# A change to a kernel

A Trainium2 kernel in raw Bass. Each change is traced through the code before it is run; then its result is given, and at the end why.

## The inputs

From the reference program:

~~~python
kernel_name = 'mk_xattn_ffn_d2_seqx_r4_843b65'
~~~

The reference program's inputs, by name, type and shape:

~~~text
x: float32 [2, 512, 256]
ctx_1024: float32 [2, 1024, 256]
fside_Bx16xSxS2_0: float32 [2, 16, 512, 1024]
fside_SxS2_0: float32 [512, 1024]
mask_1x1xSxS2_bk1: bool [1, 1, 512, 1024]
mask_BxS2_bf0: bool [2, 1024]
L0_xattn_Wq: float32 [256, 256]
L0_xattn_bq: float32 [256]
L0_xattn_Wk: float32 [256, 256]
L0_xattn_bk: float32 [256]
L0_xattn_Wv: float32 [256, 256]
L0_xattn_bv: float32 [256]
L0_xattn_Wo: float32 [256, 256]
L0_xattn_bo: float32 [256]
L0_ffn_router_w: float32 [256, 8]
L0_ffn_w0_kernel: float32 [8, 256, 1368]
L0_ffn_w1_kernel: float32 [8, 256, 1368]
L0_ffn_wo_kernel: float32 [8, 1368, 256]
L1_xattn_Wq: float32 [256, 256]
L1_xattn_bq: float32 [256]
L1_xattn_Wk: float32 [256, 256]
L1_xattn_bk: float32 [256]
L1_xattn_Wv: float32 [256, 256]
L1_xattn_bv: float32 [256]
L1_xattn_Wo: float32 [256, 256]
L1_xattn_bo: float32 [256]
L1_ffn_conf_w: float32 [8, 256]
L1_ffn_conf_b: float32 [8]
L1_ffn_gate_w: float32 [8, 1024, 256]
L1_ffn_up_w: float32 [8, 1024, 256]
L1_ffn_down_w: float32 [8, 256, 1024]
L1_ffn_wealth: float32 [8]
~~~

## The kernel

This version passes the check below. Parts that the changes do not touch are left out, as marked.

~~~python
from contextlib import ExitStack, contextmanager
import concourse.bass as bass
from concourse import mybir
F32 = mybir.dt.float32
BF16 = mybir.dt.bfloat16
U8 = mybir.dt.uint8
U32 = mybir.dt.uint32
I32 = mybir.dt.int32
ALU = mybir.AluOpType
ACT = mybir.ActivationFunctionType
AX = mybir.AxisListType
P = 128
# ... lines 13 to 20 left out
NG = NH // HG
# ... lines 22 to 38 left out
NU = NG * B
# ... lines 40 to 122 left out
def row_plan(before):
    after = [(u, j) for u in range(1, NU) for j in range(32)]
    plan = {(-1, 0): after[:before]}
    at = before
    for u in range(NU):
# ... lines 128 to 141 left out
class RowRing:
    BANKS = 3
    def __init__(self, pr, c, l, m, first, plan):
# ... lines 145 to 157 left out
        for u in range(NU):
            for kt in range(KT):
                order += [("job", *x) for x in plan[u, kt][:3]]
                if u + 1 < NU and kt in TURN_AT:
# ... lines 162 to 166 left out
    def free(self, pe, *x):
        n = self.place[x] - self.BANKS
        if n >= 0:
# ... lines 170 to 172 left out
            elif u == 0:
# ... lines 174 to 240 left out
    def written(self, pe, u, c2):
        if u:
            pe.wait_ge(self.rows_in[c2], 16 * u)
        elif self.first == 0:
# ... lines 245 to 280 left out
def opening(pr, m):
    nc, t = pr.nc, pr.t
    with pr.stage() as c:
# ... lines 284 to 335 left out
        with nc.Block(no_gpsimd_drain=True) as block:
# ... lines 337 to 438 left out
            def _(pe):
                def cell(n, ks=range(DT)):
                    kind, dt, ch = cells[n]
                    w, src = (wk, ctxT) if kind == "k" else (wq, pr.yT)
                    for k in ks:
                        if k == 0:
# ... lines 445 to 452 left out
                            elif n >= NA + 3:
# ... lines 454 to 469 left out
                def value(n):
                    if n < 2:
                        pe.wait_ge(s_yT, 3 + n)
                    elif n < OWN + 2:
# ... lines 474 to 992 left out
def attend(pr, l, m):
    nc, t = pr.nc, pr.t
    with pr.stage() as c:
# ... lines 996 to 1003 left out
        st_ready, exp_done, pv_done = (pr.sem(f"{x}{l}") for x in ("st_ready", "exp_done", "pv_done"))
# ... lines 1005 to 1011 left out
        def unbiased(u, kt, h):
            if u == NU - 1 and kt == KT - 1:
                return False
            return h < (1 if l == 1 and u < NU - 1 and kt % 2 else 2)
        if l == 1:
# ... lines 1017 to 1019 left out
            raw_ready, raw_done, summed, first_exp, second_sum = (
                pr.sem(x) for x in ("raw_ready", "raw_done", "summed", "first_exp", "second_sum"))
            ask = Queries(pr, c, m, prob, row.ps, st_ps)
            ahead = RouterAhead(pr, c, 1, m, row.junk, row.ps[:, 2], o_ps[:, 0, 64:72], o_ps[:, 0])
        with nc.Block(no_gpsimd_drain=True) as block:
            @block.sync
            def _(sp):
# ... lines 1027 to 1038 left out
                for u in range(NU - 1):
                    if u >= 1 and u + 3 < NU:
# ... lines 1041 to 1045 left out
                if l == 0:
                    sp.wait_ge(st_ready, (NU - 1) * 16)
                    sp.dma_start(pr.late_ctx(), t["ctxT"].rearrange("(t p) n -> p t n", p=P)).then_inc(pr.late_in, 16)
                    sp.wait_ge(pv_done, 2 + (NU - 1) * KT)
# ... lines 1050 to 1052 left out
            def _(pool):
# ... lines 1054 to 1060 left out
                    if l == 0 and b == 1:
                        bias = m.bv[:, own].rearrange("p (h d) -> p h d", h=HG).unsqueeze(1).broadcast_to([P, KT, HG, DH])
                        nc.gpsimd.tensor_tensor(V[b][:, :, :, 0:DH], src, bias, ALU.add).then_inc(v_copied, 1)
                    else:
                        nc.gpsimd.tensor_copy(V[b][:, :, :, 0:DH], src).then_inc(v_copied, 1)
                if l == 1:
                    ask.pool(pool)
                    row.fill(pool)
                    ahead.spread(pool)
                    def add_bias(n):
                        pool.wait_ge(v_read, 4 * n + 4)
                        nc.gpsimd.tensor_tensor(m.vals[:, 4 * n:4 * n + 4], m.vals[:, 4 * n:4 * n + 4],
                                                m.bv[:].unsqueeze(1).broadcast_to([P, 4, D]),
                                                ALU.add).then_inc(v_sum, 1)
                    pool.wait_ge(m.ctx_in, 48)
                    add_bias(0)
                    add_bias(1)
                    row.cut(pool, 0, 0, 0)
                    values(0, 0, 0)
                    add_bias(2)
                    row.cut(pool, 0, 0, 1)
                    add_bias(3)
                    pool.wait_ge(ask.norm.s_rstd, 5)
                    ahead.deviation(pool, ask.norm.var, ask.norm.rstd)
                    ahead.finish(pool, 1)
                else:
                    values(0, 0, 0)
                def keep(u, kt):
                    pool.wait_ge(exp_done, u * 16 + kt * 2 + 3)
                    if u == 0:
                        pool.wait_ge(keep_made, kt + 1)
                    passed(pool, pool_step)
                    pair = prob[:, kt % 2, 0:2].bitcast(I32)
                    nc.gpsimd.tensor_tensor(pair, pair, keep_cols[:, kt].unsqueeze(1).broadcast_to([P, 2, SQ]),
                                            ALU.mult).then_inc(kept, 1)
                def add_mask(u, kt):
                    n = u * KT + kt
                    pool.wait_ge(m.cols_in[kt // 4], 16)
                    pool.wait_ge(raw_done, n + 1)
                    passed(pool, pool_step)
                    one = prob[:, n % 2, 0]
                    nc.gpsimd.tensor_tensor(one, one, m.cols[kt // 4][:, kt % 4], ALU.add).then_inc(summed, 1)
                for u in range(NU - 1):
                    if l == 0:
                        for kt in range(KT):
                            keep(u, kt)
                            if kt == 0:
                                values(u + 1, *divmod(u + 1, B))
                            if kt == (1 if u else 2):
                                row.cut(pool, u + 1, (u + 1) % B, 0)
                            if kt == (4 if u else 5):
                                row.cut(pool, u + 1, (u + 1) % B, 1)
                    else:
                        for kt in range(KT):
                            add_mask(u, kt)
                            if kt == 0:
                                values(u + 1, *divmod(u + 1, B))
                            if kt == (1 if u else 2):
                                row.cut(pool, u + 1, (u + 1) % B, 0)
                            if kt == (4 if u else 5):
                                row.cut(pool, u + 1, (u + 1) % B, 1)
                pool.wait_ge(m.wo_in, 16)
                nc.gpsimd.tensor_tensor(pr.x[:], pr.x[:], m.bo[:].unsqueeze(1).broadcast_to([P, NT, D]),
                                        ALU.add).then_inc(x_bias, 1)
                pool.wait_ge(x_bias, 1)
                if l == 0:
                    raw, wk = pr.late_wk()
                    pool.wait_ge(pr.late_in, 64)
                    nc.gpsimd.tensor_copy(by_inner(wk), by_head(raw)).then_inc(x_bias, 1)
                    pool.wait_ge(x_bias, 2)
            @block.tensor
            def _(pe):
                pe.sem_inc(pv_done, 2)
                def head_scores(u, kt, h):
                    i, b = divmod(u, B)
                    n, last = u * KT + kt, u == NU - 1 and kt > 0
                    if last and h == 0:
                        pe.wait_ge(masked, kt)
                    elif last and h == 2:
                        pe.wait_ge(exp_done, 2 * n + 1)
# ... lines 1141 to 1146 stand in the diff
                        row.written(pe, u, h // 2)
                    alone = unbiased(u, kt, h)
                    mm = narrow(pe, st_ps[:, h], stack(K[b], ROWS, i % 2, h, slice(kt * P, (kt + 1) * P)),
                                stack(Q[b], ROWS, i % 2, h, slice(0, SQ)), start=True, stop=alone)
                    if alone and h == 1:
                        mm.then_inc(st_ready, 1)
                    elif alone and l == 1 and u < NU - 1:
                        mm.then_inc(raw_ready, 1)
                def head_bias(kt, h):
                    if l == 0:
                        mm = narrow(pe, st_ps[:, h], pr.ident_bf, m.bias_hi[:, kt], start=False, stop=True)
                    else:
                        for j in range(4):
                            mm = pe.matmul(st_ps[32 * j:32 * j + 32, h], pr.ident3[:], m.bias3[:, j, kt],
                                           start=False, stop=True)
                    if h % 2:
                        mm.then_inc(st_ready, 1)
                def weigh(u, kt):
                    pe.wait_ge(exp_done, u * 16 + 2 * kt + 4)
                    if u < NU - 1:
                        pe.wait_ge(first_exp if l else kept, u * KT + kt + 1)
                    if kt == 0:
                        pe.wait_ge(evac_done, u + 2)
                        pe.wait_ge(v_copied, u + 1)
                    for h in range(HG):
                        mm = pe.matmul(o_ps[32 * h:32 * h + 32, 0], V[u % B][:, kt, h], prob[:, kt % 2, h],
                                       start=(kt == 0), stop=(kt == KT - 1))
                    mm.then_inc(pv_done, 1)
                def value(n):
                    if n >= 4:
                        pe.wait_ge(v_read, n - 3)
                    else:
                        pe.wait_ge(ask.hi_done, n + 1)
                    for k in range(DT):
                        mm = pe.matmul(st_ps[:, n % 4, 0:D], m.ctx[:, k, n * P:(n + 1) * P], m.wv[:, k],
                                       start=(k == 0), stop=(k == DT - 1))
                    mm.then_inc(v_ready, 1)
                def stay_warm(n):
                    for _ in range(n):
                        pe.matmul(o_ps[:, 0, 0:D], pr.ident[:], pr.x[:, 0], start=True, stop=True)
                if l == 1:
                    stay_warm(8)
                    ask.tensor(pe, ahead)
                    ahead.old_part(pe, range(NT), ahead.out_ps)
                    ahead.new_part(pe)
                    pe.wait_ge(ask.norm.s_yT, NT // 2)
                    for _ in range(3):
                        pe.matmul(row.ps[:, 2, 0:D], pr.ident[:], pr.x[:, 0], start=True, stop=True)
                pe.wait_ge(load[0], 16 * N_DMA)
                if l == 0:
                    pe.sem_inc(row.ready, 32 + len(plan[-1, 0]))
                    pe.wait_ge(load[1], 16 * N_DMA)
                else:
                    pe.wait_ge(m.pad_in, 16 * B)
                    pe.wait_ge(m.ctx_in, 48)
                    for n in range(B * KT):
                        row.scores(pe, [(0, 2 * n), (0, 2 * n + 1)])
                        value(n)
                        if n == 12:
                            row.turn(pe, 0, 0)
                    pe.wait_ge(ahead.out_done, 3)
                    stay_warm(4)
                    row.turn(pe, 0, 1)
                    pe.wait_ge(load[1], 16 * N_DMA)
                    pe.wait_ge(m.bias3_in, 48)
                    pe.wait_ge(v_read, B * KT)
                def step(u, kt):
                    jobs = plan[u, kt]
                    for v, j in jobs:
                        if j == 0:
                            pe.wait_ge(load[v % B], (v // B + 1) * (16 * N_DMA))
                    if l == 0:
                        for h in range(HG):
                            head_scores(u, kt, h)
                            if not unbiased(u, kt, h):
                                head_bias(kt, h)
                            if h:
                                row.scores(pe, jobs[h - 1:h])
                    else:
                        head_scores(u, kt, 0)
                        row.scores(pe, jobs[:1])
                        head_scores(u, kt, 1)
                        head_scores(u, kt, 2)
                        row.scores(pe, jobs[1:2])
                        head_scores(u, kt, 3)
                        row.scores(pe, jobs[2:3])
                        for h in range(HG):
                            if not unbiased(u, kt, h):
                                head_bias(kt, h)
                    if u + 1 < NU and kt in TURN_AT:
                        row.turn(pe, u + 1, TURN_AT.index(kt))
                    if kt or u:
                        weigh(*divmod(u * KT + kt - 1, KT))
                    row.scores(pe, jobs[3:])
                for u in range(NU):
                    for kt in range(KT):
                        step(u, kt)
                weigh(NU - 1, KT - 1)
            @block.scalar
            def _(act):
                act.sem_inc(exp_done, 2)
                act.sem_inc(evac_done, 2)
                if l == 1:
                    ask.scalar(act)
                    nc.scalar.activation(m.warm[:], pr.desc[:], ACT.Exp)
                    ahead.store_new(act)
                    ahead.store_old(act, range(NT), ahead.out_ps, 1)
                    for n in range(B * KT):
                        act.wait_ge(v_ready, n + 1)
                        nc.scalar.activation(m.vals[:, n], st_ps[:, n % 4, 0:D], ACT.Copy).then_inc(v_read, 1)
                        if n == 13:
                            row.write(act, 0, 0)
                    row.write(act, 0, 1)
                    act.wait_ge(ask.lo_done, ask.NQ)
                def make_keep(kt):
                    nc.scalar.activation(keep_cols[:, kt], m.mask_cols[:, kt].bitcast(U8), ACT.Copy,
                                         bias=1.0, scale=-1.0).then_inc(keep_made, 1)
                if l == 0:
                    make_keep(0)
                def evacuate(u):
                    i, b = divmod(u, B)
                    act.wait_ge(pv_done, u * 8 + KT + 2)
                    nc.scalar.activation(m.out[:, i, b], o_ps[:, 0], ACT.Copy).then_inc(evac_done, 1)
                def exps(n, hp):
                    act.wait_ge(st_ready, 2 * n + hp + 1)
                    nc.scalar.activation(prob[:, n % 2, 2 * hp:2 * hp + 2], st_ps[:, 2 * hp:2 * hp + 2],
                                         ACT.Exp).then_inc(exp_done, 1)
                def raw_out(n):
                    act.wait_ge(raw_ready, n + 1)
                    nc.scalar.activation(prob[:, n % 2, 0], st_ps[:, 0], ACT.Copy).then_inc(raw_done, 1)
                def first_head(n):
                    act.wait_ge(summed, n + 1)
                    nc.scalar.activation(prob[:, n % 2, 0], prob[:, n % 2, 0], ACT.Exp).then_inc(first_exp, 1)
                def second_head(n):
                    if n % 2 == 0:
                        act.wait_ge(second_sum, n // 2 + 1)
                        src = prob[:, n % 2, 1]
                    else:
                        act.wait_ge(st_ready, 2 * n + 1)
                        src = st_ps[:, 1]
                    nc.scalar.activation(prob[:, n % 2, 1], src, ACT.Exp).then_inc(exp_done, 1)
                def exps_masked(n, kt):
                    act.wait_ge(masked, kt + 1)
                    nc.scalar.activation(prob[:, n % 2, 0:2], prob[:, n % 2, 0:2], ACT.Exp).then_inc(exp_done, 1)
                for u in range(NU):
                    for kt in range(KT):
                        n = u * KT + kt
                        act.wait_ge(pv_done, n + 1)
                        if l == 1 and u < NU - 1:
# ... lines 1296 to 1303 stand in the diff
                            exps(n, 1)
                            exps_masked(n, kt)
                        else:
                            exps(n, 0)
                            exps(n, 1)
                        if l == 0 and u == 0 and kt + 1 < KT:
                            make_keep(kt + 1)
                        if kt == 0 and u:
                            evacuate(u - 1)
                        if u + 1 < NU and kt in TURN_AT:
                            row.keep_lines(act, u + 1, TURN_AT.index(kt))
                evacuate(NU - 1)
            @block.vector
            def _(dve):
                if l == 0:
                    dve.sem_inc(row.done, 32 + len(plan[-1, 0]))
                else:
                    ask.vector(dve, ahead)
                    dve.wait_ge(m.rows_in, 16)
                    row.maxima(dve, [(0, j) for j in range(32)])
                def second_mask(u, kt):
                    n = u * KT + kt
                    dve.wait_ge(m.cols_in[kt // 4], 16)
                    dve.wait_ge(st_ready, 2 * n + 1)
                    dve.wait_ge(pv_done, n + 1)
                    nc.vector.tensor_tensor(prob[:, n % 2, 1], st_ps[:, 1], m.cols[kt // 4][:, kt % 4],
                                            ALU.add).then_inc(second_sum, 1)
                for u in range(NU):
                    for kt in range(KT):
                        row.maxima(dve, plan[u, kt][:1])
                        if l == 1 and u < NU - 1 and kt % 2 == 0:
                            second_mask(u, kt)
                        row.maxima(dve, plan[u, kt][1:])
                for kt in range(KT - 1):
                    n = (NU - 1) * KT + kt
                    dve.wait_ge(st_ready, 2 * n + 1)
                    dve.wait_ge(pv_done, n + 1)
                    if l == 1:
                        dve.wait_ge(m.cols_in[kt // 4], 16)
                    mask = m.cols[kt // 4][:, kt % 4] if l else m.bias_hi[:, kt]
                    nc.vector.tensor_tensor(prob[:, kt % 2, 0:2], st_ps[:, 0:2],
                                            mask.unsqueeze(1).broadcast_to([P, 2, SQ]), ALU.add).then_inc(masked, 1)
def project(pr, c, l, m):
    nc = pr.nc
    sums = pr.sb(c, f"sums{l}", [P, 2, NH], F32)
    rec = pr.sb(c, f"rec{l}", [P, 2, NH], F32)
    o = pr.sb(c, f"o_tok{l}", [P, 2, D], F32)
    oT = pr.sb(c, f"o_T{l}", [P, 2, DT, P], F32)
    o_ps = pr.banks(c, f"o_tok_ps{l}", 3)
    t_ps = pr.banks(c, f"o_T_ps{l}", 2)
    y_ps = pr.banks(c, f"y_ps{l}", 2)
    o_ready, sum_done, rec_done, o_done = (pr.sem(f"{x}{l}") for x in ("o_ready", "sum_done", "rec_done", "o_done"))
    t_ready, t_done, y_ready, x_done = (pr.sem(f"{x}{l}") for x in ("t_ready", "t_done", "y_ready", "x_done"))
    lw_done = pr.sem(f"lw_done{l}")
    with nc.Block(no_gpsimd_drain=True) as block:
        if l == 1:
            @block.sync
            def _(sp):
                out = pr.t["out"].rearrange("(t p) d -> p t d", p=P)
                for n in range(X_PARTS):
                    at = slice(n * NT // X_PARTS, (n + 1) * NT // X_PARTS)
                    sp.wait_ge(x_done, at.stop)
                    sp.dma_start(out[:, at], pr.x[:, at]).then_inc(pr.x_saved, 16)
        @block.tensor
        def _(pe):
            def to_tokens(i):
                b, q = divmod(i, QT)
                if i >= 3:
                    pe.wait_ge(o_done, i - 2)
                for g in range(NG):
                    mm = pe.transpose(o_ps[:, i % 3, g * P:(g + 1) * P], m.out[:, g, b, q * P:(q + 1) * P], pr.ident[:])
                mm.then_inc(o_ready, 1)
            def back(i):
                pe.wait_ge(o_done, i + 1)
                if i >= 2:
                    pe.wait_ge(t_done, i - 1)
                for k in range(DT):
                    mm = pe.transpose(t_ps[:, i % 2, k * P:(k + 1) * P], o[:, i % 2, k * P:(k + 1) * P], pr.ident[:])
                mm.then_inc(t_ready, 1)
            def output(i):
# ... lines 1384 to 1819 left out
def moe_top2(pr):
    nc, t = pr.nc, pr.t
    with pr.stage() as c:
# ... lines 1823 to 1874 left out
        b_step, c_done, r_ready, diff_done, exp_done, i_ready = (
# ... lines 1876 to 1896 left out
        with nc.Block(no_gpsimd_drain=True) as block:
# ... lines 1898 to 1979 left out
            def _(pe):
# ... lines 1981 to 1993 left out
                for n in range(2 * NT):
                    if n == 0:
                        pe.wait_ge(own_row, 1)
                    elif n >= OWN:
# ... lines 1998 to 2046 left out
            def _(act):
# ... lines 2048 to 2064 left out
                nc.scalar.activation(low[:], low[:], ACT.Exp).then_inc(exp_done, 1)
# ... lines 2066 to 2070 left out
            def _(dve):
# ... lines 2072 to 2143 left out
                dve.wait_ge(exp_done, 1)
# ... lines 2145 to 2258 left out
~~~

## The check

Each version is built for the chip and then run in the instruction-level simulator with its race detector on. The run must end, and the outputs must be finite and agree with the reference within bounds. A version can fail by a data race, a semaphore race, a deadlock, NaN or inf, wrong values, a read of memory that it has not written, or a refusal by the build. The simulator fills memory that was never written with NaN and refuses most reads of bytes that still belong to an earlier tile. The race detector takes semaphore waits and drains, with what follows from them, as order. Queue order serves between TensorE's matmuls and transposes, except in the row-tile case below; on another engine it does not order a compute instruction's write after an earlier compute instruction's read, whatever the distance. It also counts as data races, when nothing orders them, two engines on one PSUM bank and 32-partition quadrant, reads included; two matmuls from different row tiles of one tiling mode into one bank and quadrant; and two Pool instructions in which different Q7 cores both read or both write the same 16 partitions, the cores being counted from each operand's start partition. A wait on an engine's compute instruction covers its earlier compute instructions. Most reads of SBUF or PSUM bytes last written under another tensor's name are refused, padding included.

## Change 1, to the kernel above

~~~diff
--- before.py
+++ after.py
@@ -1141,6 +1141,10 @@
                     elif l == 1 and h == 0:
                         if n:
                             pe.wait_ge(raw_done, n)
+                    elif l == 1 and h == 1 and n % 2:
+                        pe.wait_ge(second_sum, n // 2 + 1)
+                    elif l == 1 and h == 2 and n % 2:
+                        pe.wait_ge(exp_done, 2 * n + 1)
                     elif h == (l, 2)[h // 2]:
                         pe.wait_ge(exp_done, 2 * n + h // 2 + 1)
                     if kt == 0 and h % 2 == 0:
@@ -1296,8 +1300,11 @@
                             raw_out(n)
                             if n:
                                 first_head(n - 1)
-                            second_head(n)
+                            if n % 2:
+                                second_head(n)
                             exps(n, 1)
+                            if n % 2 == 0:
+                                second_head(n)
                         elif u == NU - 1 and kt < KT - 1:
                             if l == 1 and kt == 0:
                                 first_head(n - 1)
~~~

### Trace

1. Hunk 1 (PE, `head_scores`): two new `elif` branches for l == 1 and odd n. Head 1 waits on `second_sum` ≥ n//2+1 and head 2 on `exp_done` ≥ 2n+1, both ahead of the general branch `h == (l, 2)[h // 2]`. They guard `st_ps[:, 1]` and `st_ps[:, 2]`. Hunk 2 (ACT, l == 1, u < NU-1): `second_head(n)` stays before `exps(n, 1)` for odd n and moves after it for even n. That touches `prob[:, n % 2]`, `st_ps[:, 2:4]` and `exp_done`. No operand, shape or allocation is new.

2. `exp_done` arithmetic after hunk 2. `act.sem_inc(exp_done, 2)` starts it at 2, with two increments per n.
   - n = 0: `exps(0, 1)` gives 3, `second_head(0)` gives 4.
   - n = 1: `second_head(1)` gives 5, `exps(1, 1)` gives 6.
   - n = 2: `exps` gives 7, `second_head` gives 8.

   In general, after an even n the value 2n+3 means heads 2 and 3 are out of PSUM; after an odd n it means head 1 is. All these increments come from ACT, so no mixture of engines can meet a wait.

3. Does head 2 still wait for the right read? For n = 1 the new branch waits for 3, which is `exps(0, 1)`: its read of `st_ps[:, 2:4]` is complete. For n = 2 the general branch waits for 2n+2 = 6, which is `exps(1, 1)`. Both match. Head 3 follows head 2 on the PE queue, under the same wait.

4. Does head 1 wait for its reader? For even n, `second_mask` on DVE reads `st_ps[:, 1]` and increments `second_sum`; the ACT `second_head` then reads only `prob[:, n % 2, 1]`. For n = 1 the new wait is `second_sum` ≥ 1, the first `second_mask`; for n = 3 it is ≥ 2, the mask of n = 2. The old PSUM data is therefore read before PE overwrites it. For n = 2 the wait stays at `exp_done` ≥ 5, which is `second_head(1)`, the reader of `st_ps[:, 1]` for odd n. No race appears in these trips.

5. Does `weigh` see all of `prob`? It waits `u * 16 + 2 * kt + 4` = 2n+4, which is both increments of n in either order, plus `first_exp` ≥ n+1. The reuse of `prob` by `second_mask` is behind `pv_done` ≥ n+1. ACT reaching `exps(n, 1)` first on even n needs `st_ready` 2n+2, which PE supplies with `head_bias(kt, 3)` in the same step; nothing there needs `second_head(n)`. The reorder adds no cycle.

6. Is the new head-1 branch limited to u < NU-1? Its condition is `l == 1 and h == 1 and n % 2`. The earlier branches take heads 0 and 2 only, so for odd n head 1 of the last unit falls into the new branch. The old code sent it to `exp_done` ≥ 2n+1.

7. Count `second_sum`. Its only printed increment is in `second_mask`, called under `if l == 1 and u < NU - 1 and kt % 2 == 0`. The semaphore is made in `attend` and is not among the arguments of `Queries`, `RouterAhead` or the row calls shown. KT is 8, from `u * 16` beside `2 * kt` and `u * 8 + KT + 2`. Each unit but the last gives 4, so the final value is 4(NU-1). The last unit's masking loop increments `masked` instead.

8. Run the last unit. At kt = 0, n = 8(NU-1) is even, so head 1 takes the general wait. At kt = 1, n = 8(NU-1)+1 is odd: head 0 waits `masked` ≥ 1, then head 1 waits `second_sum` ≥ n//2+1 = 4(NU-1)+1. That is one above the final count. With NU = 4, for example, it asks for 13 where 12 is the maximum.

9. Consequences: PE stops there in program order. `st_ready` for that n never comes, so `exps(n, 1)` on ACT stops, and DVE's second trip of the last-unit loop waits `st_ready` too. No engine can raise `second_sum`. This holds on every schedule. Earlier units run through as in steps 2 to 5, so nothing printed fails before it.

10. Forecast: the reordered exponentials and their guards are sound for u < NU-1, but the unrestricted head-1 wait reaches the last unit, where `second_sum` has no producer. The run should hang in layer 1, last unit, kt = 1.

Verdict before the run: it deadlocks (chance of passing: 3 in 100).

### Result

The version deadlocked.

~~~text
DeadlockException: Deadlock detected!
simulate(): machine quiescent with 42 timeline(s) still parked — deadlock:
  core 0 I-11154: parked on SemWait { wait: SyncWait { sync_type: semaphore, id: 150, ant_name: Some("second_sum"), wait_mode: sem_ge_imm, wait_value: Some(29), wait_reg: None }, receive_overhead_ns: 29 }
  core 0 I-11
~~~

## Trying a fix

Steps 6 to 8 found this: the cut message parks a wait on `second_sum` at 29, which is 4(NU-1)+1 with NU = 8, so n = 57 and the total is 28. The head-1 branch needs `u < NU - 1`, the condition under which `second_mask` runs.

~~~diff
--- before.py
+++ after.py
@@ -1142,5 +1142,5 @@
                         if n:
                             pe.wait_ge(raw_done, n)
-                    elif l == 1 and h == 1 and n % 2:
+                    elif l == 1 and h == 1 and n % 2 and u < NU - 1:
                         pe.wait_ge(second_sum, n // 2 + 1)
                     elif l == 1 and h == 2 and n % 2:
~~~

In the last unit head 1 falls back to `exp_done` ≥ 2n+1; for n = 57 that is `exps(56, 1)`, already supplied. Its bank stays guarded because head 0 first waits `masked` ≥ kt, after DVE's read of both heads. Odd n of earlier units keep the new wait. The head-2 branch needs no limit, since `last and h == 2` precedes it. The remaining risk is a dependence of the left-out row code on the old order of the exponentials. Chance of passing: 92 in 100.

The patched version passed the check.

The run confirms that the limit `u < NU - 1` on the head-1 branch removes the deadlock and that the reordered exponentials pass the race detector; the patched version was not run on a chip. The patch cures the fault and gives up nothing of the change: the new head-1 wait stays wherever `second_mask` runs. The doubt that the fix stated about the left-out row code did not come true in this check.

## Why change 1 failed

The rule is that a wait for a count above all that its semaphore can ever receive never ends. It comes from the code's count and the message; the Trainium skill's page on debugging hangs names unsatisfiable waits too, so a chip would hang (not run). Before the change head 1 waited on `exp_done` ≥ 2n+1 in every unit, and ACT raises that semaphore in the last unit as well.

The trace in hindsight. The forecast was right. Steps 6 to 8 decided it, and they hold. The "With NU = 4, for example" of step 8 was only an illustration, since NU's value is left out; the message supplied it. The patched version, which keeps the reordered `second_head`, bears out in the simulator what steps 2 to 5 conclude about the reordered exponentials and their waits in the units before the last.

To carry over. When a new wait is added on a semaphore whose increments stand under a loop condition, compare that condition with the wait's own, and compute the requested value against the final count in the iterations that the producer skips, such as the last unit here.
